# A change to a kernel

A Trainium2 kernel in raw Bass. Each change is traced through the code before it is run; then its result is given, and at the end why.

## The inputs

From the reference program:

~~~python
kernel_name = 'mk_adj_ffn_d1_adj_r2_bfab72'
_drawn_inputs = setup_inputs
def setup_inputs(seed: int=0):
    np.random.seed(seed)
    _w = jnp.asarray
    def _rec_inputs():
        import jax
        import jax.numpy as jnp
        _gk = jax.random.key(seed)
        x = -0.0002422 + 1 * jax.random.normal(jax.random.fold_in(_gk, 1), (16, 512, 512), jnp.float32)
        _a = jax.random.bernoulli(jax.random.fold_in(_gk, 2), 0.00390625, (16, 512, 512))
        adj = _a.astype(jnp.int32)
        return (x, adj)
    x, adj = _rec_inputs()
    def _L0_gnn_setup():
        import jax, jax.numpy as jnp
        import numpy as np
        IN_DIM = 512
        OUT_DIM = 512
        BATCH = 128
        NUM_OBJS = 100
        key = jax.random.key(seed)
        k1, k2, k3, k4, k5 = jax.random.split(key, 5)
        stdv = 1.0 / np.sqrt(OUT_DIM)
        feature = jax.random.normal(k1, (BATCH, NUM_OBJS, IN_DIM), dtype=jnp.float32)
        graph = jax.random.randint(k2, (BATCH, NUM_OBJS, NUM_OBJS), 0, 2, dtype=jnp.int32)
        weight = jax.random.uniform(k3, (IN_DIM, OUT_DIM), dtype=jnp.float32, minval=-stdv, maxval=stdv)
        wq = jax.random.uniform(k4, (IN_DIM, OUT_DIM), dtype=jnp.float32, minval=-stdv, maxval=stdv)
        wk = jax.random.uniform(k5, (IN_DIM, OUT_DIM), dtype=jnp.float32, minval=-stdv, maxval=stdv)
        return {'feature': feature, 'graph': graph, 'weight': weight, 'wq': wq, 'wk': wk}
    _L0_gnn_all = _L0_gnn_setup()
    _L0_gnn_in = {k: v for k, v in _L0_gnn_all.items() if k in ('weight', 'wq', 'wk')}
    del _L0_gnn_all
    def _L0_ffn_setup():
        import jax, jax.numpy as jnp
        import numpy as np
        D_MODEL = 512
        N_EXPERTS = 8
        CAPACITY = 256
        TOP_K = 2
        BATCH, SEQ = (4, 1024)
        key = jax.random.key(seed)
        k1, k2, k3, k4 = jax.random.split(key, 4)
        x = jax.random.normal(k1, (BATCH, SEQ, D_MODEL), dtype=jnp.float32)
        Wg = jax.random.normal(k2, (D_MODEL, N_EXPERTS), dtype=jnp.float32) * 0.02
        W1 = jax.random.normal(k3, (N_EXPERTS, D_MODEL, CAPACITY), dtype=jnp.float32) * 0.02
        W2 = jax.random.normal(k4, (N_EXPERTS, CAPACITY, D_MODEL), dtype=jnp.float32) * 0.02
        return {'x': x, 'Wg': Wg, 'W1': W1, 'W2': W2}
    _L0_ffn_all = _L0_ffn_setup()
    _L0_ffn_in = {k: v for k, v in _L0_ffn_all.items() if k in ('Wg', 'W1', 'W2')}
    del _L0_ffn_all
    return {'x': x, 'adj': adj, 'L0_gnn_weight': _L0_gnn_in['weight'], 'L0_gnn_wq': _L0_gnn_in['wq'], 'L0_gnn_wk': _L0_gnn_in['wk'], 'L0_ffn_Wg': _L0_ffn_in['Wg'], 'L0_ffn_W1': _L0_ffn_in['W1'], 'L0_ffn_W2': _L0_ffn_in['W2']}
def setup_inputs(seed=0):
    import zlib
    import numpy as np
    out = dict(_drawn_inputs(seed))
    spreads = {}
    factors = {}
    for name, (base, spread) in spreads.items():
        noise = np.random.default_rng([zlib.crc32(name.encode()), seed]).standard_normal(out[name].shape)
        drawn = base * np.exp(spread * noise) if base else spread * noise
        out[name] = jnp.asarray(drawn.astype(out[name].dtype))
    for name, factor in factors.items():
        out[name] = (out[name] * factor).astype(out[name].dtype)
    return out
~~~

## The kernel

This version passes the check below. Parts that the changes do not touch are left out, as marked.

~~~python
from contextlib import ExitStack
import concourse.bass as bass
from concourse import mybir
F32 = mybir.dt.float32
F16 = mybir.dt.float16
I32 = mybir.dt.int32
U32 = mybir.dt.uint32
ALU = mybir.AluOpType
ACT = mybir.ActivationFunctionType
AX = mybir.AxisListType.X
RMAX = bass.bass_isa.ReduceOp.max
P = 128
EPS = 1e-5
SX = 2.0 ** 8
SW = 2.0 ** 8
TO32 = 2.0 ** -11
TO_Y = 1.0 / (32.0 * SW)
# ... lines 18 to 20 left out
def build_program(nc, x, adj, weight, wq, wk, Wg, W1, W2, out):
    B, N, D = x.shape
    E, _, C = W1.shape
    JT = N // P
    KT = D // P
    CT = C // P
    T = B * N
    TILES = B * JT
    ROWS = 256
    SUB = ROWS // P
# ... lines 31 to 40 stand in the diff
    out_v = out.rearrange("b (p j) d -> b p (j d)", j=JT)
    out_rows = out.rearrange("b n d -> (b n) d")
    w1_v = W1.rearrange("e (k p) c -> e p k c", p=P)
    w2_v = W2.rearrange("e (k p) d -> e p k d", p=P)
    with ExitStack() as ctx:
        def sb(name, shape, dt):
            return ctx.enter_context(nc.sbuf_tensor(name, shape, dt))
# ... lines 48 to 51 left out
        ident = sb("ident", [P, P], F32)
        ident16 = sb("ident16", [P, P], F16)
        before = sb("before", [P, P], F16)
        ones16 = sb("ones16", [P, P], F16)
        minus_half = sb("minus_half", [P, JT], F32)
        expert_iota = sb("expert_iota", [P, E], F32)
        WM = sb("WM", [P, 2, KT, D], F16)
        WV = sb("WV", [P, 2, KT, D], F16)
# ... lines 60 to 66 left out
        XBUF = sb("XBUF", [P, RING * SUB * WIDE], F32)
# ... lines 68 to 70 left out
        XN = sb("XN", [P, JT, D], F32)
# ... lines 72 to 76 left out
        RL = sb("RL", [P, 2, N], F32)
# ... lines 78 to 94 left out
        slotf = sb("slotf", [P, 2, JT], F32)
        R = sb("R", [P, E], F32)
# ... lines 97 to 102 stand in the diff
        dump = sb("dump", [P, 1], F32)
        pos0 = sb("pos0", [P, 2, E], F32)
        dpos = sb("dpos", [P, 2, E], F32)
        bad = sb("bad", [P, 2, E], F32)
        total1 = sb("total1", [P, 1], F32)
        cnti = sb("cnti", [P, E], I32)
        ntile = sb("ntile", [P, E], F32)
        tend = sb("tend", [P, E], F32)
        tstart = sb("tstart", [P, E], F32)
        tile_iota = sb("tile_iota", [P, NF], F32)
        TAB = sb("TAB", [P, 2, NT], I32)
        padrow = sb("padrow", [P, 2, E], I32)
        iota_p = sb("iota_p", [P, 2, E], F32)
# ... lines 116 to 118 left out
        to_y = sb("to_y", [P, E], F32)
# ... lines 120 to 144 left out
        eebits = sb("eebits", [P, 2 * E], I32)
        eibits = sb("eibits", [P, 1], I32)
        esc = sb("esc", [P, 1], F32)
        ACC = [pb(f"ACC{j}", [P, 512], F32) for j in range(4)]
        TX = [pb(f"TX{j}", [P, 512], F32) for j in range(2)]
# ... lines 150 to 176 left out
        s_xtl = sem("s_xtl")
        s_mk = sem("s_mk")
        s_mtp = sem("s_mtp")
        s_mkt = sem("s_mkt")
# ... lines 181 to 196 left out
        s_res = sem("s_res")
        s_x1 = sem("s_x1_stored")
# ... lines 199 to 202 left out
        s_x2h = sem("s_x2h")
        s_x2p = sem("s_x2p")
        s_x2t = sem("s_x2t")
        s_x2l = sem("s_x2l")
# ... lines 207 to 215 left out
        s_row = sem("s_row")
        s_pick = sem("s_pick")
        s_slot = sem("s_slot")
        s_sc2 = [sem(f"s_scat{i}") for i in range(2)]
        s_tab = sem("s_tab")
        s_pad = sem("s_pad")
        s_pad_at = sem("s_pad_at")
        s_xf = [sem(f"s_xf{i}") for i in range(RING)]
        s_fp = sem("s_fp")
        s_fh = sem("s_fh")
        s_fl = sem("s_fl")
        s_wx = sem("s_wx")
        s_fr = sem("s_fr")
        s_hp = sem("s_hp")
        s_hh = sem("s_hh")
        s_hl = sem("s_hl")
        s_yp = sem("s_yp")
# ... lines 233 to 237 left out
        s_g0 = sem("s_g0")
        s_ea = sem("s_ea")
        s_eg = sem("s_eg")
        s_es = sem("s_es")
        s_eh = sem("s_eh")
        s_el = sem("s_el")
        WQR = PR[:, :, :, :].rearrange("p a j n -> p (a j n)").bitcast(F32)
        WKR = TT[:, :, :, :].rearrange("p a j n -> p (a j n)").bitcast(F32)
        WVR = VV[:, :, :, :].rearrange("p a j n -> p (a j n)").bitcast(F32)
# ... lines 247 to 253 stand in the diff
        HH = RL[:, :, :].rearrange("p a n -> p (a n)").bitcast(F16).rearrange("p (b a n) -> p b a n", b=2, a=2)
        YF = XTH[:, :, :, :].rearrange("p a j n -> p (a j n)").bitcast(F32).rearrange(
            "p (b s d) -> p b s d", b=2, s=SUB)
        HB = [ACC[0], ACC[1]]
        YB = [[ACC[2], ACC[3]], [MT, RB]]
        WX = WV[:, :, :, :].rearrange("p a k n -> p (a k n)").bitcast(F32)[:, 0:NT * E].rearrange(
            "p (t e) -> p t e", e=E)
        scratch = WM[:, :, :, :].rearrange("p a k n -> p (a k n)").bitcast(F32)
        past, pastn = [scratch[:, a * NF * E:(a + 1) * NF * E].rearrange("p (t e) -> p t e", e=E) for a in range(2)]
# ... lines 263 to 271 stand in the diff
        def tokens(par):
            return X2S[:, par, :, :].bitcast(I32)[:, :, D:D + 1]
        def Xt(par, j):
            return X[:, par, j * D:(j + 1) * D]
        @block.sync
        def _(sp):
            def load_x(b, par, first=False):
                if not first:
                    sp.wait_ge(s_x2h, 4 * (b - 1))
                    settle(sp)
                    sp.wait_ge(s_x1, 16 * (b - 1))
# ... lines 283 to 291 left out
            def load_adj(b, first=False):
# ... lines 293 to 295 left out
                sp.dma_start(ADJ[:, :], adj_v[b]).then_inc(s_adj, 16)
# ... lines 297 to 303 left out
            sp.dma_start(wg_raw[:, :].rearrange("p (k e) -> p k e", k=KT),
                         Wg.rearrange("(k p) e -> p k e", p=P)).then_inc(s_wg, 16)
            load_adj(0, first=True)
# ... lines 307 to 312 stand in the diff
                    load_adj(b + 2)
                if not (last and par == 1):
# ... lines 315 to 320 stand in the diff
            graph(0, 0)
            graph(0, 1)
            graph(1, 0)
            graph(1, 1)
            with sp.Fori(2, B // 2 - 1) as i:
                graph(i, 0)
# ... lines 327 to 347 stand in the diff
            with sp.Fori(NF // RING, NT // RING) as i:
                for q in range(RING):
                    load_rows(RING * i + q, q)
        @block.gpsimd
        def _(pool):
            pool.memset(ident[:, :], 0.0).then_inc(s_const, 1)
            pool.memset(ones16[:, :], 1.0).then_inc(s_const, 1)
            pool.memset(X2S[:, :, :, D:WIDE], 0.0).then_inc(s_const, 1)
# ... lines 356 to 407 left out
            def scatter(r, par):
                pool.wait_ge(s_slot, 2 * (r + 1))
                settle(pool)
                pool.wait_ge(s_gate, 6 * (r + 1))
                settle(pool)
                for j in range(JT):
                    for c in range(2):
                        pool.indirect_dma_start(
                            out=sorted_x, out_offset=bass.IndirectOffsetOnAxis(ap=slot[:, par, c, j:j + 1], axis=0),
                            in_=X2S[:, par, j, :], in_offset=None).then_inc(s_sc2[par], 16)
# ... lines 418 to 439 left out
            with pool.Fori(2, B // 2 - 1) as i:
                graph(i, 0)
                graph(i, 1)
            graph(B // 2 - 1, 0, last=True)
# ... lines 444 to 450 stand in the diff
                        out=sorted_x, out_offset=bass.IndirectOffsetOnAxis(ap=padrow[:, h, e:e + 1], axis=0),
                        in_=pad_rows[:, h, :], in_offset=None).then_inc(s_pad, 16)
            def add_rows(n, q, first=False):
                pool.wait_ge(s_y0, n + 1)
                pool.wait_ge(s_y1, n + 1)
                if not first:
                    pool.wait_ge(s_add[1 - q % 2], 16 * (n - q % 2) + (0 if q % 2 == 0 else 32))
                settle(pool)
                for s in range(SUB):
                    pool.indirect_dma_start(
# ... lines 461 to 472 stand in the diff
                pool.wait_ge(s_add[par], 32 * (NT // 2))
        @block.scalar
        def _(act):
            for t in range(0, 8, 2):
                act.wait_ge(s_wtp, t + 1)
                dst = (WQT if t < 4 else WKT)[:, (t % 4) * D:(t % 4 + 1) * D]
                act.activation(dst, BANKS[t % 6][:, :], ACT.Copy).then_inc(s_wta, 1)
# ... lines 480 to 488 left out
            def xt_high(b, par, tiles=range(JT)):
                for j in tiles:
                    act.wait_ge(s_xtp, 4 * b + j + 1)
                    act.activation(XTH[:, par, :, j * P:(j + 1) * P],
                                   TX[j % 2][:, :].rearrange("p (k n) -> p k n", k=KT), ACT.Copy).then_inc(s_xth, 1)
            def mask_t(b, halves=range(2)):
                for h in halves:
                    act.wait_ge(s_mtp, 2 * b + h + 1)
                    act.activation(MKT[:, 2 * h:2 * h + 2, :].rearrange("p j n -> p (j n)"), MASKB[h],
                                   ACT.Copy).then_inc(s_mkt, 1)
            def x2_t(r, j):
                act.wait_ge(s_x2p, 4 * r + j + 1)
                if not isinstance(r, int) or r > 0 or j >= 2:
                    act.wait_ge(s_lg, 4 * r + j - 1)
                act.activation(X2T[:, j % 2, 0:KT, :], TX[j % 2][:, :].rearrange("p (k n) -> p k n", k=KT),
                               ACT.Copy).then_inc(s_x2t, 1)
# ... lines 505 to 510 stand in the diff
                act.activation(WM[:, 0, k, :], ACC[k][:, :], ACT.Copy, scale=wsc[:, 0:1]).then_inc(s_whi, 1)
            for k in range(KT):
                act.activation(WV[:, 0, k, :], WVR[:, k * D:(k + 1) * D], ACT.Copy, scale=wsc[:, 1:2]).then_inc(s_whi, 1)
# ... lines 514 to 517 left out
            def graph(i, par, last=False):
                b = 2 * i + par
                front = not (last and par == 1)
# ... lines 521 to 548 left out
                for j in range(JT):
# ... lines 550 to 555 left out
                    act.activation(VV[:, 0, j, :], ACC[j][:, :], ACT.Copy, scale=TO32).then_inc(s_vh, 1)
                if routed:
                    gate(b - 1)
                if front:
                    xt_high(b + 1, 1 - par, [0, 1])
# ... lines 561 to 566 stand in the diff
            graph(1, 1)
            with act.Fori(2, B // 2 - 1) as i:
                graph(i, 0)
# ... lines 570 to 586 stand in the diff
                act.wait_ge(s_fr, 3 * (n + 1))
# ... lines 588 to 599 stand in the diff
                    if not (last and q == RING - 1):
                        rows_high(n + 1, (q + 1) % 2)
                    hidden(n, q % 2)
                    result(n - 1, (q - 1) % RING)
# ... lines 604 to 608 left out
        def _(dve):
# ... lines 610 to 692 left out
            def x2_low(r, j):
                dve.wait_ge(s_x2t, 4 * r + j + 1)
                dve.tensor_tensor(X2T[:, j % 2, KT:2 * KT, :], TX[j % 2][:, :].rearrange("p (k n) -> p k n", k=KT),
                                  X2T[:, j % 2, 0:KT, :], ALU.subtract).then_inc(s_x2l, 1)
# ... lines 697 to 721 left out
            ef = ebits[:, :].bitcast(F32)
# ... lines 723 to 726 left out
            for k in range(KT):
# ... lines 728 to 730 left out
                dve.scalar_tensor_tensor(out=WM[:, 1, k, :], in0=ACC[k][:, :], scalar=wsc[:, 0:1],
                                         in1=WM[:, 0, k, :], op0=ALU.mult, op1=ALU.subtract).then_inc(s_wlo, 1)
            for k in range(KT):
                dve.wait_ge(s_whi, KT + k + 1)
                dve.scalar_tensor_tensor(out=WV[:, 1, k, :], in0=WVR[:, k * D:(k + 1) * D], scalar=wsc[:, 1:2],
                                         in1=WV[:, 0, k, :], op0=ALU.mult, op1=ALU.subtract).then_inc(s_wlo, 1)
            dve.wait_ge(s_whi, 2 * KT + 1)
            dve.scalar_tensor_tensor(out=WG[:, 1, :, :].rearrange("p k e -> p (k e)"), in0=wg_raw[:, :],
# ... lines 739 to 744 stand in the diff
            largest(0)
            def graph(i, par, last=False):
                b = 2 * i + par
                front = not (last and par == 1)
                routed = not isinstance(b, int) or b > 0
                def weight_scale():
                    dve.wait_ge(s_eg, b + 1)
                    dve.tensor_scalar(emx[:, :], emxa[:, :], 2.0 ** -60, 2.0 ** 60, ALU.max,
                                      ALU.min).then_inc(s_es, 1)
                    dve.wait_ge(s_es, 4 * b + 1)
# ... lines 755 to 809 left out
                for j in range(JT):
# ... lines 811 to 813 left out
                    if j == 3 and routed:
                        route(b - 1)
                    dve.wait_ge(s_vh, 4 * b + j + 1)
                    dve.scalar_tensor_tensor(out=VV[:, 1, j, :], in0=ACC[j][:, :], scalar=TO32, in1=VV[:, 0, j, :],
# ... lines 818 to 826 stand in the diff
                    if j == 1 and routed:
                        place(b - 1, 1 - par, i - 1 + par)
                    if j == 2 and front:
# ... lines 830 to 835 left out
            with dve.Fori(2, B // 2 - 1) as i:
                graph(i, 0)
# ... lines 838 to 916 stand in the diff
                    dve.wait_ge(s_y0, n - RING + 1)
                    dve.wait_ge(s_add[q % 2], 16 * (n - RING - q % 2) + 32)
                settle(dve)
                dve.tensor_copy(token[:, q, :].unsqueeze(2), XF[:, q, :, :].bitcast(I32)[:, :, D:D + 1]).then_inc(s_fr, 1)
                dve.tensor_tensor(gsel[:, q, :, :], XF[:, q, :, D + 1:D + 1 + E],
                                  WX[:, bass.ds(n, 1), :].broadcast_to([P, SUB, E]), ALU.mult).then_inc(s_fr, 1)
                dve.wait_ge(s_fr, 3 * n + 2)
                settle(dve)
                dve.tensor_reduce(fr[:, q, :], gsel[:, q, :, :], AX, ALU.add).then_inc(s_fr, 1)
            def result(n, q, again=True):
                if again:
                    dve.wait_ge(s_add[q % 2], 16 * (n - q % 2))
                dve.wait_ge(s_fr, 3 * (n + 1))
# ... lines 930 to 943 stand in the diff
                        rows_low(n + 1, (q + 1) % 2)
# ... lines 945 to 951 stand in the diff
        @block.tensor
        def _(pe):
            def product(bank, left, right, terms, arrive=None):
                last = None
                for k in range(terms):
                    if arrive is not None:
                        arrive(k)
                    for n, (a, c) in enumerate(((0, 0), (0, 1), (1, 0))):
                        last = pe.matmul(bank, left(a, k), right(c, k), start=(k == 0 and n == 0),
# ... lines 961 to 983 left out
            def xt(b, tiles=range(JT)):
                for j in tiles:
# ... lines 986 to 992 left out
                    for k in range(KT):
                        mm = pe.transpose(TX[j % 2][:, k * P:(k + 1) * P], XN[:, j, k * P:(k + 1) * P], ident[:, :])
                    mm.then_inc(s_xtp, 1)
            def mask_t(b, halves=range(2)):
                pe.wait_ge(s_mk, b + 1)
                cols = MK[:, :].rearrange("p (n m j) -> p n j m", n=JT, j=JT)
                for h in halves:
                    if h == 1:
                        pe.wait_ge(s_xtl, 4 * (b + 1))
                    for j in range(2):
                        for n in range(JT):
                            o = j * N + n * P
                            mm = pe.transpose(MASKB[h][:, o:o + P], cols[:, n, 2 * h + j, :], ident16[:, :])
                    mm.then_inc(s_mtp, 1)
            def x2_t(r, par, j, b=None):
                pe.wait_ge(s_x2h, 4 * r + j + 1)
                if j >= 2:
                    pe.wait_ge(s_x2l, 4 * r + j - 1)
                elif b is not None:
                    pe.wait_ge(s_xtl, 4 * b + 3 + j)
# ... lines 1013 to 1019 stand in the diff
            def logits(r, j):
                pe.wait_ge(s_x2l, 4 * r + j + 1)
                if j == 0 and (not isinstance(r, int) or r > 0):
                    pe.wait_ge(s_lgc, r)
                    pe.wait_ge(s_row, 2 * r)
                product(RB[:, j * E:(j + 1) * E], lambda a, k: X2T[:, j % 2, a * KT + k, :],
                        lambda c, k: WG[:, c, k, :], KT).then_inc(s_lg, 1)
            def positions(r):
                pe.wait_ge(s_ohs, r + 1)
                out0 = 64
                pe.matmul(RB[:, out0:out0 + JT * E], before[:, :], OHS[:, :, :].rearrange("p j e -> p (j e)"),
                          start=True, stop=False, skip_group_check=True)
                for j in range(JT):
                    for later in range(j + 1, JT + 1):
# ... lines 1034 to 1039 stand in the diff
            def graph(i, par, last=False):
                b = 2 * i + par
                front = not (last and par == 1)
                XA = (XTH[:, par], XTL[:, par])
                pe.wait_ge(s_xtl, 4 * (b + 1))
                for j in range(JT):
                    if isinstance(b, int) and b == 0:
                        pass
                    else:
                        pe.wait_ge(s_res, 4 * b - 3 + j)
# ... lines 1050 to 1075 left out
                for j in range(JT):
# ... lines 1077 to 1079 left out
                    if j == 0 and front:
                        xt(b + 1, [2, 3])
                    if j == 0 and routed:
# ... lines 1083 to 1088 stand in the diff
            graph(1, 1)
            with pe.Fori(2, B // 2 - 1) as i:
                graph(i, 0)
# ... lines 1092 to 1113 stand in the diff
                if not isinstance(n, int) or n > 1:
                    pe.wait_ge(s_hl, n - 1)
                settle(pe)
                W = (W1H, W1L)
                w = e * (KT * C)
                for m in range(CT):
                    mm = product(HB[par][:, m * ROWS:(m + 1) * ROWS],
                                 lambda a, k: W[a][:, :, :].rearrange("p e n -> p (e n)")[
                                     :, bass.ds(w + (k * C + m * P), P)],
                                 lambda c, k: XFT[:, par, c, k, :], KT)
                mm.then_inc(s_hp, 1)
            def expert_out(n, q, e):
                par = q % 2
                pe.wait_ge(s_hh, n + 1)
                pe.wait_ge(s_hl, n + 1)
                W = (W2H, W2L)
                w = e * (CT * D)
                for s in range(SUB):
                    if not isinstance(n, int) or n > 1:
                        pe.wait_ge((s_y0, s_y1)[s], n - 1)
                    product(YB[par][s][:, :],
                            lambda a, m: HH[:, par, a, m * ROWS + s * P:m * ROWS + (s + 1) * P],
                            lambda c, m: W[c][:, :, :].rearrange("p e n -> p (e n)")[:, bass.ds(w + m * D, D)],
# ... lines 1137 to 1155 stand in the diff
_OUTS = [((16, 512, 512), 'float32')]
def kernel(**inputs):
# ... lines 1158 to 1174 left out
~~~

## The check

Each version is built for the chip and then run in the instruction-level simulator with its race detector on. The run must end, and the outputs must be finite and agree with the reference within bounds. A version can fail by a data race, a semaphore race, a deadlock, NaN or inf, wrong values, a read of memory that it has not written, or a refusal by the build. The simulator fills memory that was never written with NaN and refuses most reads of bytes that still belong to an earlier tile. The race detector takes semaphore waits and drains, with what follows from them, as order. Queue order serves between TensorE's matmuls and transposes, except in the row-tile case below; on another engine it does not order a compute instruction's write after an earlier compute instruction's read, whatever the distance. It also counts as data races, when nothing orders them, two engines on one PSUM bank and 32-partition quadrant, reads included; two matmuls from different row tiles of one tiling mode into one bank and quadrant; and two Pool instructions in which different Q7 cores both read or both write the same 16 partitions, the cores being counted from each operand's start partition. A wait on an engine's compute instruction covers its earlier compute instructions. Most reads of SBUF or PSUM bytes last written under another tensor's name are refused, padding included.

## Change 1, to the kernel above

~~~diff
--- before.py
+++ after.py
@@ -31,10 +31,12 @@
     REGION = T + ROWS
     NF = 2 * T // ROWS
     NT = NF + E
+    EARLY = 8
     RING = 4
     META = 16
     WIDE = D + META
     assert JT == 4 and KT == 4 and CT == 2 and E == 8 and B % 2 == 0 and NF % RING == 0 and E % RING == 0
+    assert EARLY == 2 * RING and (2 * (T - 2 * N) - E * (ROWS - 1)) // ROWS >= EARLY
     sorted_x = nc.dram_tensor("sorted_x", [E * REGION + P, WIDE], F32).ap()
     x_v = x.rearrange("b (p j) d -> b p (j d)", j=JT)
     adj_v = adj.rearrange("b (p j) m -> b p (j m)", j=JT)
@@ -97,6 +99,8 @@
         base = sb("base", [P, E], F32)
         earlier = sb("earlier", [P, E, E], F32)
         cnt = sb("cnt", [P, E], F32)
+        taken = sb("taken", [P, E], F32)
+        rest = sb("rest", [P, E], F32)
         few = sb("few", [P, E], F32)
         oh0 = sb("oh0", [P, 2, E], F32)
         cex0 = sb("cex0", [P, 2, E], F32)
@@ -247,7 +251,7 @@
         WQT = W2H[:, E - 4:E, :].rearrange("p e n -> p (e n)").bitcast(F32)
         WKT = W2L[:, E - 4:E, :].rearrange("p e n -> p (e n)").bitcast(F32)
         BANKS = ACC + TX
-        X = XBUF[:, 0:2 * JT * D].rearrange("p (b n) -> p b n", b=2)
+        X = XBUF[:, :].rearrange("p (b n) -> p b n", b=2)[:, :, 0:JT * D]
         XF = XBUF[:, :].rearrange("p (q s n) -> p q s n", q=RING, s=SUB)
         XFT = XN[:, :, :].rearrange("p j d -> p (j d)").bitcast(F16).rearrange(
             "p (b a k n) -> p b a k n", b=2, a=2, k=KT)
@@ -263,9 +267,10 @@
         tin, tex, tst, trow, valid = [scratch[:, (2 * E + a) * NF:(2 * E + a + 1) * NF] for a in range(5)]
         tmpee = scratch[:, (2 * E + 6) * NF:(2 * E + 6) * NF + E * E].rearrange("p (a b) -> p a b", b=E)
         MASKB = [MT[:, :].bitcast(F16), TX[0][:, :].bitcast(F16)]
-        N_TAB = 20
+        N_EARLY = 22
+        N_TAB = N_EARLY + 23
         N_PAD = 9
-        N_WX = 8
+        N_WX = 5
         block = ctx.enter_context(nc.Block())
         def settle(engine):
             engine.sem_inc(s_passed, 1)
@@ -307,6 +312,15 @@
             load_x(1, 1, first=True)
             sp.dma_start(wraw[:, :].rearrange("p (k c) -> p k c", k=KT), w1_v[0]).then_inc(s_wr, 16)
             load_adj(1)
+            def load_rows(n, q, free=True):
+                row = sp.value_load(TAB[0:1, 1, bass.ds(n, 1)], min_val=0, max_val=E * REGION - ROWS)
+                if free:
+                    sp.wait_ge(s_fp, SUB * (n - RING + 1))
+                    settle(sp)
+                    sp.wait_ge(s_fr, 3 * (n - RING + 1))
+                    settle(sp)
+                src = sorted_x[bass.ds(row, ROWS), :].rearrange("(s p) n -> p s n", s=SUB)
+                sp.dma_start(XF[:, q], src).then_inc(s_xf[q], 16)
             def graph(i, par, last=False):
                 b = 2 * i + par
                 if not last:
@@ -315,6 +329,14 @@
                     if not (isinstance(b, int) and b == 0):
                         load_x(b + 1, 1 - par)
                     load_weights(i + par, 1 - par, b + 1)
+                if last and par == 1:
+                    sp.wait_ge(s_x2h, 4 * (B - 1))
+                    sp.wait_ge(s_x1, 16 * (B - 1))
+                    sp.wait_ge(s_tab, N_EARLY)
+                    for h in range(2):
+                        sp.wait_ge(s_sc2[h], 2 * JT * 16 * (B // 2 - 1))
+                    load_rows(0, 0, free=False)
+                    load_rows(1, 1, free=False)
                 sp.wait_ge(s_res, 4 * (b + 1))
                 settle(sp)
                 sp.dma_start(out_v[b], X[:, par, :]).then_inc(s_x1, 16)
@@ -327,21 +349,14 @@
                 graph(i, 1)
             graph(B // 2 - 1, 0, last=True)
             graph(B // 2 - 1, 1, last=True)
-            def load_rows(n, q, free=True):
-                row = sp.value_load(TAB[0:1, 1, bass.ds(n, 1)], min_val=0, max_val=E * REGION - ROWS)
-                if free:
-                    sp.wait_ge(s_fp, SUB * (n - RING + 1))
-                    settle(sp)
-                    sp.wait_ge(s_fr, 3 * (n - RING + 1))
-                    settle(sp)
-                src = sorted_x[bass.ds(row, ROWS), :].rearrange("(s p) n -> p s n", s=SUB)
-                sp.dma_start(XF[:, q], src).then_inc(s_xf[q], 16)
+            sp.wait_ge(s_x2h, 4 * B)
+            sp.wait_ge(s_x1, 16 * B)
+            for n in range(2, EARLY):
+                load_rows(n, n % RING, free=n >= RING)
             for par in range(2):
                 sp.wait_ge(s_sc2[par], 2 * JT * 16 * (B // 2))
             sp.wait_ge(s_tab, N_TAB)
-            for q in range(RING):
-                load_rows(q, q, free=False)
-            with sp.Fori(1, NF // RING) as i:
+            with sp.Fori(EARLY // RING, NF // RING) as i:
                 for q in range(RING):
                     load_rows(RING * i + q, q)
             sp.wait_ge(s_pad, 2 * E * 16)
@@ -444,7 +459,6 @@
             graph(B // 2 - 1, 1, last=True)
             layernorm_scale(B - 1, 1)
             rows(B - 1, 1, B // 2 - 1)
-            scatter(B - 1, 1)
             def pad(e):
                 for h in range(2):
                     pool.indirect_dma_start(
@@ -461,12 +475,15 @@
                         out=out_rows, out_offset=bass.IndirectOffsetOnAxis(ap=token[:, q, s:s + 1], axis=0),
                         in_=YF[:, q % 2, s, :], in_offset=None, compute_op=ALU.add).then_inc(s_add[q % 2], 16)
             pool.wait_ge(s_x1, 16 * B)
-            for n in range(E):
-                add_rows(n, n % RING, first=n == 0)
-                if n == 0:
-                    pool.wait_ge(s_pad_at, N_PAD)
-                pad(n)
-            with pool.Fori(E // RING, NT // RING) as i:
+            add_rows(0, 0, first=True)
+            scatter(B - 1, 1)
+            for n in range(1, RING):
+                add_rows(n, n)
+            pool.wait_ge(s_pad_at, N_PAD)
+            for e in range(E):
+                add_rows(RING + e, e % RING)
+                pad(e)
+            with pool.Fori((RING + E) // RING, NT // RING) as i:
                 for q in range(RING):
                     add_rows(RING * i + q, q)
             for par in range(2):
@@ -505,6 +522,11 @@
             def gate(r):
                 act.wait_ge(s_dl, r + 1)
                 act.activation(gx[:, :], DL[:, :], ACT.Exp, scale=k_gate[:, 0:1]).then_inc(s_gexp, 1)
+            def rows_high(n, par):
+                for s in range(SUB):
+                    act.wait_ge(s_fp, SUB * n + s + 1)
+                    act.activation(XFT[:, par, 0, :, s * P:(s + 1) * P],
+                                   TX[s][:, :].rearrange("p (k n) -> p k n", k=KT), ACT.Copy).then_inc(s_fh, 1)
             xn_tiles(0, 0)
             act.wait_ge(s_sc, 4)
             for k in range(KT):
@@ -561,6 +583,8 @@
                     mask_t(b + 1, [0])
                     xt_high(b + 1, 1 - par, [2, 3])
                     mask_t(b + 1, [1])
+                else:
+                    rows_high(0, 0)
             graph(0, 0)
             graph(0, 1)
             graph(1, 0)
@@ -570,17 +594,9 @@
                 graph(i, 1)
             graph(B // 2 - 1, 0, last=True)
             graph(B // 2 - 1, 1, last=True)
-            for j in range(JT):
-                x2_t(B - 1, j)
-            gate(B - 1)
             def hidden(n, par):
                 act.wait_ge(s_hp, n + 1)
                 act.activation(HH[:, par, 0, :], HB[par][:, :], ACT.Relu).then_inc(s_hh, 1)
-            def rows_high(n, par):
-                for s in range(SUB):
-                    act.wait_ge(s_fp, SUB * n + s + 1)
-                    act.activation(XFT[:, par, 0, :, s * P:(s + 1) * P],
-                                   TX[s][:, :].rearrange("p (k n) -> p k n", k=KT), ACT.Copy).then_inc(s_fh, 1)
             def result(n, q, again=True):
                 if again:
                     act.wait_ge(s_add[q % 2], 16 * (n - q % 2))
@@ -588,12 +604,22 @@
                 act.wait_ge(s_yp, 2 * n + 1)
                 act.activation(YF[:, q % 2, 0, :], YB[q % 2][0][:, :], ACT.Copy,
                                scale=fr[:, q, 0:1]).then_inc(s_y0, 1)
-            rows_high(0, 0)
-            for n in range(RING):
-                rows_high(n + 1, (n + 1) % 2)
-                hidden(n, n % 2)
-                if n > 0:
-                    result(n - 1, n - 1, again=n > 2)
+            rows_high(1, 1)
+            hidden(0, 0)
+            hidden(1, 1)
+            x2_t(B - 1, 0)
+            x2_t(B - 1, 1)
+            result(0, 0, again=False)
+            x2_t(B - 1, 2)
+            x2_t(B - 1, 3)
+            rows_high(2, 0)
+            gate(B - 1)
+            hidden(2, 0)
+            rows_high(3, 1)
+            hidden(3, 1)
+            rows_high(4, 0)
+            result(1, 1, again=False)
+            result(2, 2)
             def tiles(i, last=False):
                 for q in range(RING):
                     n = RING * i + q
@@ -739,6 +765,100 @@
                                      scalar=wsc[:, 2:3], in1=WG[:, 0, :, :].rearrange("p k e -> p (k e)"),
                                      op0=ALU.mult, op1=ALU.subtract).then_inc(s_wlo, 1)
             xt_low(0, 0)
+            def rows_low(n, par):
+                for s in range(SUB):
+                    dve.wait_ge(s_fh, SUB * n + s + 1)
+                    dve.tensor_tensor(XFT[:, par, 1, :, s * P:(s + 1) * P],
+                                      TX[s][:, :].rearrange("p (k n) -> p k n", k=KT),
+                                      XFT[:, par, 0, :, s * P:(s + 1) * P], ALU.subtract).then_inc(s_fl, 1)
+            def chain(signal, count, done=0):
+                at = [done]
+                def step(instruction):
+                    at[0] += 1
+                    assert at[0] <= count
+                    instruction.then_inc(signal, 1)
+                    dve.wait_ge(signal, at[0])
+                return step
+            def over(small, outer):
+                return small[:, :].unsqueeze(1).broadcast_to([P, outer, E])
+            def along(t, count):
+                return t[:, 0:count].unsqueeze(2).broadcast_to([P, count, E])
+            def full_tiles(step):
+                step(dve.tensor_tensor(cnt[:, :], R[:, :], base[:, :], ALU.subtract))
+                step(dve.tensor_copy(cnti[:, :], cnt[:, :]))
+                step(dve.tensor_scalar(cnti[:, :], cnti[:, :], ROWS.bit_length() - 1, None, ALU.logical_shift_right))
+                step(dve.tensor_copy(ntile[:, :], cnti[:, :]))
+            def first_tiles(step):
+                step(dve.tensor_tensor(tmpee[:, :, :], earlier[:, :, :], over(ntile, E), ALU.mult))
+                step(dve.tensor_reduce(tstart[:, :], tmpee[:, :, :], AX, ALU.add))
+                step(dve.tensor_tensor(tend[:, :], tstart[:, :], ntile[:, :], ALU.add))
+            def tiles_experts(step, tiles, count):
+                few_past, few_pastn = past[:, 0:count, :], pastn[:, 0:count, :]
+                step(dve.tensor_tensor(few_past, along(tiles, count), over(tend, count), ALU.is_ge))
+                step(dve.tensor_tensor(few_pastn, few_past, over(ntile, count), ALU.mult))
+                step(dve.tensor_reduce(tex[:, 0:count], few_past, AX, ALU.add))
+                step(dve.tensor_reduce(tst[:, 0:count], few_pastn, AX, ALU.add))
+            def early_table():
+                dve.wait_ge(s_row, 2 * (B - 2))
+                step = chain(s_tab, N_EARLY)
+                full_tiles(step)
+                first_tiles(step)
+                tiles_experts(step, tile_iota, EARLY)
+                step(dve.tensor_tensor(trow[:, 0:EARLY], tile_iota[:, 0:EARLY], tst[:, 0:EARLY], ALU.subtract))
+                step(dve.tensor_scalar(trow[:, 0:EARLY], trow[:, 0:EARLY], float(ROWS), None, ALU.mult))
+                step(dve.scalar_tensor_tensor(out=TAB[:, 1, 0:EARLY], in0=tex[:, 0:EARLY], scalar=float(REGION),
+                                              in1=trow[:, 0:EARLY], op0=ALU.mult, op1=ALU.add))
+                step(dve.tensor_copy(TAB[:, 0, 0:EARLY], tex[:, 0:EARLY]))
+                dve.wait_ge(s_es, 4 * B)
+                ef = eebits[:, :].bitcast(F32)
+                step(dve.tensor_tensor(to_y[:, :], ef[:, 0:E], ef[:, E:2 * E], ALU.mult))
+                step(dve.tensor_scalar(to_y[:, :], to_y[:, :], TO_Y, None, ALU.mult))
+                step(dve.tensor_tensor(past[:, 0:EARLY, :], along(tex, EARLY), over(expert_iota, EARLY), ALU.is_equal))
+                step(dve.tensor_tensor(WX[:, 0:EARLY, :], past[:, 0:EARLY, :], over(to_y, EARLY), ALU.mult))
+                step(dve.tensor_reduce(taken[:, :], past[:, 0:EARLY, :].rearrange("p t e -> p e t"), AX, ALU.add))
+                step(dve.tensor_scalar(rest[:, :], taken[:, :], float(ROWS), None, ALU.mult))
+                step(dve.tensor_tensor(rest[:, :], rest[:, :], base[:, :], ALU.add))
+            def table():
+                dve.wait_ge(s_row, 2 * B)
+                late = NF - EARLY
+                step = chain(s_tab, N_TAB, N_EARLY)
+                full_tiles(step)
+                step(dve.tensor_copy(TAB[:, 0, NF:NT], expert_iota[:, :]))
+                step(dve.scalar_tensor_tensor(out=TAB[:, 1, NF:NT], in0=ntile[:, :], scalar=float(ROWS),
+                                              in1=base[:, :], op0=ALU.mult, op1=ALU.add))
+                step(dve.tensor_tensor(ntile[:, :], ntile[:, :], taken[:, :], ALU.subtract))
+                first_tiles(step)
+                step(dve.tensor_scalar(total1[:, :], tend[:, E - 1:E], -1.0, None, ALU.add))
+                step(dve.tensor_scalar(tin[:, 0:late], tile_iota[:, 0:late], total1[:, 0:1], None, ALU.min))
+                tiles_experts(step, tin, late)
+                step(dve.tensor_tensor(trow[:, 0:late], tin[:, 0:late], tst[:, 0:late], ALU.subtract))
+                step(dve.tensor_tensor(past[:, 0:late, :], along(tex, late), over(expert_iota, late), ALU.is_equal))
+                step(dve.tensor_tensor(pastn[:, 0:late, :], past[:, 0:late, :], over(rest, late), ALU.mult))
+                step(dve.tensor_reduce(tst[:, 0:late], pastn[:, 0:late, :], AX, ALU.add))
+                step(dve.scalar_tensor_tensor(out=TAB[:, 1, EARLY:NF], in0=trow[:, 0:late], scalar=float(ROWS),
+                                              in1=tst[:, 0:late], op0=ALU.mult, op1=ALU.add))
+                step(dve.tensor_copy(TAB[:, 0, EARLY:NF], tex[:, 0:late]))
+            def padding():
+                dve.wait_ge(s_g0, 2)
+                step = chain(s_pad_at, N_PAD)
+                step(dve.tensor_scalar(dump[:, :], iota_p[:, 0, 0:1], float(E * REGION), None, ALU.add))
+                step(dve.tensor_scalar(few[:, :], cnt[:, :], float(ROWS), None, ALU.is_lt))
+                step(dve.tensor_tensor(bad[:, :, :], oh0[:, :, :], over(few, 2), ALU.mult))
+                step(dve.tensor_tensor(dpos[:, :, :], cex0[:, :, :], over(few, 2), ALU.mult))
+                step(dve.tensor_tensor(pos0[:, :, :], iota_p[:, :, :], dpos[:, :, :], ALU.subtract))
+                step(dve.tensor_tensor(pos0[:, :, :], pos0[:, :, :], over(R, 2), ALU.add))
+                step(dve.tensor_scalar(dpos[:, :, :], pos0[:, :, :], -1.0, dump[:, 0:1], ALU.mult, ALU.add))
+                step(dve.tensor_tensor(dpos[:, :, :], dpos[:, :, :], bad[:, :, :], ALU.mult))
+                step(dve.tensor_tensor(padrow[:, :, :], pos0[:, :, :], dpos[:, :, :], ALU.add))
+            def factor_table():
+                late = NF - EARLY
+                step = chain(s_wx, N_WX)
+                step(dve.tensor_scalar(valid[:, 0:late], tile_iota[:, 0:late], total1[:, 0:1], None, ALU.is_le))
+                step(dve.tensor_tensor(past[:, 0:late, :], past[:, 0:late, :], along(valid, late), ALU.mult))
+                step(dve.tensor_tensor(WX[:, EARLY:NF, :], past[:, 0:late, :], over(to_y, late), ALU.mult))
+                step(dve.tensor_tensor(tmpee[:, :, :], expert_iota[:, :].unsqueeze(2).broadcast_to([P, E, E]),
+                                       over(expert_iota, E), ALU.is_equal))
+                step(dve.tensor_tensor(WX[:, NF:NT, :], tmpee[:, :, :], over(to_y, E), ALU.mult))
             def largest(b):
                 dve.wait_ge(s_wr, 16 * (b + 1))
                 dve.tensor_reduce(emx[:, :], wraw[:, :], AX, ALU.max, apply_absolute_value=True).then_inc(s_ea, 1)
@@ -818,9 +938,13 @@
                                              op0=ALU.mult, op1=ALU.subtract).then_inc(s_vl, 1)
                 if front:
                     xt_low(b + 1, 1 - par, [0, 1])
+                else:
+                    early_table()
                 for j in range(JT):
                     if j == 1 and front:
                         xt_low(b + 1, 1 - par, [2, 3])
+                    if j == 2 and not front:
+                        rows_low(0, 0)
                     dve.wait_ge(s_op, 4 * b + j + 1)
                     dve.scalar_tensor_tensor(out=Xt(par, j), in0=ACC[j][:, :], scalar=g_res[:, 0:1], in1=Xt(par, j),
                                              op0=ALU.mult, op1=ALU.add).then_inc(s_res, 1)
@@ -838,79 +962,10 @@
                 graph(i, 1)
             graph(B // 2 - 1, 0, last=True)
             graph(B // 2 - 1, 1, last=True)
-            for j in range(JT):
-                x2_low(B - 1, j)
-            route(B - 1)
-            place(B - 1, 1, B // 2 - 1)
-            def chain(signal, count):
-                done = [0]
-                def step(instruction):
-                    done[0] += 1
-                    assert done[0] <= count
-                    instruction.then_inc(signal, 1)
-                    dve.wait_ge(signal, done[0])
-                return step
-            def over(small, outer):
-                return small[:, :].unsqueeze(1).broadcast_to([P, outer, E])
-            dve.wait_ge(s_row, 2 * B)
-            step = chain(s_tab, N_TAB)
-            step(dve.tensor_tensor(cnt[:, :], R[:, :], base[:, :], ALU.subtract))
-            step(dve.tensor_copy(cnti[:, :], cnt[:, :]))
-            step(dve.tensor_scalar(cnti[:, :], cnti[:, :], ROWS.bit_length() - 1, None, ALU.logical_shift_right))
-            step(dve.tensor_copy(ntile[:, :], cnti[:, :]))
-            step(dve.tensor_tensor(tmpee[:, :, :], earlier[:, :, :], over(ntile, E), ALU.mult))
-            step(dve.tensor_reduce(tstart[:, :], tmpee[:, :, :], AX, ALU.add))
-            step(dve.tensor_tensor(tend[:, :], tstart[:, :], ntile[:, :], ALU.add))
-            step(dve.tensor_scalar(total1[:, :], tend[:, E - 1:E], -1.0, None, ALU.add))
-            step(dve.tensor_scalar(tin[:, :], tile_iota[:, :], total1[:, 0:1], None, ALU.min))
-            step(dve.tensor_tensor(past[:, :, :], tin[:, :].unsqueeze(2).broadcast_to([P, NF, E]), over(tend, NF),
-                                   ALU.is_ge))
-            step(dve.tensor_tensor(pastn[:, :, :], past[:, :, :], over(ntile, NF), ALU.mult))
-            step(dve.tensor_reduce(tex[:, :], past[:, :, :], AX, ALU.add))
-            step(dve.tensor_reduce(tst[:, :], pastn[:, :, :], AX, ALU.add))
-            step(dve.tensor_tensor(trow[:, :], tin[:, :], tst[:, :], ALU.subtract))
-            step(dve.tensor_scalar(trow[:, :], trow[:, :], float(ROWS), None, ALU.mult))
-            step(dve.scalar_tensor_tensor(out=trow[:, :], in0=tex[:, :], scalar=float(REGION), in1=trow[:, :],
-                                          op0=ALU.mult, op1=ALU.add))
-            step(dve.tensor_copy(TAB[:, 0, 0:NF], tex[:, :]))
-            step(dve.tensor_copy(TAB[:, 1, 0:NF], trow[:, :]))
-            step(dve.tensor_copy(TAB[:, 0, NF:NT], expert_iota[:, :]))
-            step(dve.scalar_tensor_tensor(out=TAB[:, 1, NF:NT], in0=ntile[:, :], scalar=float(ROWS), in1=base[:, :],
-                                          op0=ALU.mult, op1=ALU.add))
-            dve.wait_ge(s_g0, 2)
-            step = chain(s_pad_at, N_PAD)
-            step(dve.tensor_scalar(dump[:, :], iota_p[:, 0, 0:1], float(E * REGION), None, ALU.add))
-            step(dve.tensor_scalar(few[:, :], cnt[:, :], float(ROWS), None, ALU.is_lt))
-            step(dve.tensor_tensor(bad[:, :, :], oh0[:, :, :], over(few, 2), ALU.mult))
-            step(dve.tensor_tensor(dpos[:, :, :], cex0[:, :, :], over(few, 2), ALU.mult))
-            step(dve.tensor_tensor(pos0[:, :, :], iota_p[:, :, :], dpos[:, :, :], ALU.subtract))
-            step(dve.tensor_tensor(pos0[:, :, :], pos0[:, :, :], over(R, 2), ALU.add))
-            step(dve.tensor_scalar(dpos[:, :, :], pos0[:, :, :], -1.0, dump[:, 0:1], ALU.mult, ALU.add))
-            step(dve.tensor_tensor(dpos[:, :, :], dpos[:, :, :], bad[:, :, :], ALU.mult))
-            step(dve.tensor_tensor(padrow[:, :, :], pos0[:, :, :], dpos[:, :, :], ALU.add))
-            ef = eebits[:, :].bitcast(F32)
-            step = chain(s_wx, N_WX)
-            step(dve.tensor_tensor(to_y[:, :], ef[:, 0:E], ef[:, E:2 * E], ALU.mult))
-            step(dve.tensor_scalar(to_y[:, :], to_y[:, :], TO_Y, None, ALU.mult))
-            step(dve.tensor_tensor(past[:, :, :], tex[:, :].unsqueeze(2).broadcast_to([P, NF, E]),
-                                   over(expert_iota, NF), ALU.is_equal))
-            step(dve.tensor_scalar(valid[:, :], tile_iota[:, :], total1[:, 0:1], None, ALU.is_le))
-            step(dve.tensor_tensor(past[:, :, :], past[:, :, :], valid[:, :].unsqueeze(2).broadcast_to([P, NF, E]),
-                                   ALU.mult))
-            step(dve.tensor_tensor(WX[:, 0:NF, :], past[:, :, :], over(to_y, NF), ALU.mult))
-            step(dve.tensor_tensor(tmpee[:, :, :], expert_iota[:, :].unsqueeze(2).broadcast_to([P, E, E]),
-                                   over(expert_iota, E), ALU.is_equal))
-            step(dve.tensor_tensor(WX[:, NF:NT, :], tmpee[:, :, :], over(to_y, E), ALU.mult))
             def hidden(n, par):
                 dve.wait_ge(s_hh, n + 1)
                 dve.scalar_tensor_tensor(out=HH[:, par, 1, :], in0=HB[par][:, :], scalar=0.0, in1=HH[:, par, 0, :],
                                          op0=ALU.max, op1=ALU.subtract).then_inc(s_hl, 1)
-            def rows_low(n, par):
-                for s in range(SUB):
-                    dve.wait_ge(s_fh, SUB * n + s + 1)
-                    dve.tensor_tensor(XFT[:, par, 1, :, s * P:(s + 1) * P],
-                                      TX[s][:, :].rearrange("p (k n) -> p k n", k=KT),
-                                      XFT[:, par, 0, :, s * P:(s + 1) * P], ALU.subtract).then_inc(s_fl, 1)
             def factors(n, q, turn):
                 dve.wait_ge(s_xf[q], turn)
                 if not isinstance(n, int) or n >= RING:
@@ -930,14 +985,28 @@
                 dve.wait_ge(s_yp, 2 * n + 2)
                 dve.tensor_scalar(YF[:, q % 2, 1, :], YB[q % 2][1][:, :], fr[:, q, 1:2], None,
                                   ALU.mult).then_inc(s_y1, 1)
-            rows_low(0, 0)
-            for n in range(RING):
-                rows_low(n + 1, (n + 1) % 2)
-                hidden(n, n % 2)
-                if n > 0:
-                    result(n - 1, n - 1, again=n > 2)
-                factors(n, n, 16)
-            def tiles(i, last=False):
+            rows_low(1, 1)
+            hidden(0, 0)
+            hidden(1, 1)
+            x2_low(B - 1, 0)
+            x2_low(B - 1, 1)
+            factors(0, 0, 16)
+            result(0, 0, again=False)
+            x2_low(B - 1, 2)
+            x2_low(B - 1, 3)
+            route(B - 1)
+            rows_low(2, 0)
+            hidden(2, 0)
+            rows_low(3, 1)
+            place(B - 1, 1, B // 2 - 1)
+            hidden(3, 1)
+            rows_low(4, 0)
+            factors(1, 1, 16)
+            result(1, 1, again=False)
+            factors(2, 2, 16)
+            result(2, 2)
+            factors(3, 3, 16)
+            def tiles(i, last=False, between=(None,) * RING):
                 for q in range(RING):
                     n = RING * i + q
                     if not (last and q == RING - 1):
@@ -945,7 +1014,10 @@
                     hidden(n, q % 2)
                     result(n - 1, (q - 1) % RING)
                     factors(n, q, 16 * (i + 1))
-            with dve.Fori(1, NT // RING - 1) as i:
+                    if between[q]:
+                        between[q]()
+            tiles(1, between=(table, padding, factor_table, None))
+            with dve.Fori(2, NT // RING - 1) as i:
                 tiles(i)
             tiles(NT // RING - 1, last=True)
             result(NT - 1, RING - 1)
@@ -1013,7 +1085,7 @@
                     if j == 0:
                         pe.wait_ge(s_mkt, 2 * (b + 1))
                 else:
-                    pe.wait_ge(s_mkt, 2 * B)
+                    pe.wait_ge(s_fl, SUB * 2)
                 for k in range(KT):
                     mm = pe.transpose(TX[j % 2][:, k * P:(k + 1) * P], X2S[:, par, j, k * P:(k + 1) * P], ident[:, :])
                 mm.then_inc(s_x2p, 1)
@@ -1034,6 +1106,14 @@
                         mm = pe.matmul(RB[:, out0 + later * E:out0 + (later + 1) * E], ones16[:, :], OHS[:, j, :],
                                        start=False, stop=(j == JT - 1), skip_group_check=True)
                 mm.then_inc(s_pos, 1)
+            def rows_t(n, q, turn):
+                pe.wait_ge(s_xf[q], turn)
+                for s in range(SUB):
+                    if not isinstance(n, int) or n > 0:
+                        pe.wait_ge(s_fl, SUB * (n - 1) + s + 1)
+                    for k in range(KT):
+                        mm = pe.transpose(TX[s][:, k * P:(k + 1) * P], XF[:, q, s, k * P:(k + 1) * P], ident[:, :])
+                    mm.then_inc(s_fp, 1)
             xt(0)
             mask_t(0)
             pe.wait_ge(s_wlo, 2 * KT + 1)
@@ -1083,6 +1163,11 @@
                         positions(b - 1)
                     if j == 1 and front:
                         mask_t(b + 1, [1])
+                    if j == 2 and not front:
+                        pe.wait_ge(s_xtl, 4 * B)
+                        pe.wait_ge(s_mkt, 2 * B)
+                        pe.wait_ge(s_x2l, 4 * (B - 1))
+                        rows_t(0, 0, 16)
             graph(0, 0)
             graph(0, 1)
             graph(1, 0)
@@ -1092,22 +1177,6 @@
                 graph(i, 1)
             graph(B // 2 - 1, 0, last=True)
             graph(B // 2 - 1, 1, last=True)
-            for j in range(JT):
-                x2_t(B - 1, 1, j)
-                logits(B - 1, j)
-            positions(B - 1)
-            pe.wait_ge(s_x2l, 4 * B)
-            pe.wait_ge(s_el, B)
-            pe.wait_ge(s_row, 2 * B)
-            pe.wait_ge(s_tab, N_TAB)
-            def rows_t(n, q, turn):
-                pe.wait_ge(s_xf[q], turn)
-                for s in range(SUB):
-                    if not isinstance(n, int) or n > 0:
-                        pe.wait_ge(s_fl, SUB * (n - 1) + s + 1)
-                    for k in range(KT):
-                        mm = pe.transpose(TX[s][:, k * P:(k + 1) * P], XF[:, q, s, k * P:(k + 1) * P], ident[:, :])
-                    mm.then_inc(s_fp, 1)
             def hidden(n, q, e):
                 par = q % 2
                 pe.wait_ge(s_fl, SUB * (n + 1))
@@ -1137,19 +1206,44 @@
                             CT).then_inc(s_yp, 1)
             def expert(n):
                 return pe.value_load(TAB[0:1, 0, bass.ds(n, 1)], min_val=0, max_val=E - 1)
-            def tiles(i, first=False, last=False):
-                es = [None if first else expert(RING * i - 1)] + [expert(RING * i + q) for q in range(RING)]
+            def tiles(i, last=False):
+                es = [expert(RING * i + q) for q in range(-1, RING)]
                 for q in range(RING):
                     n = RING * i + q
                     if not (last and q == RING - 1):
                         rows_t(n + 1, (q + 1) % RING, 16 * (i + 1) + (16 if q == RING - 1 else 0))
                     hidden(n, q, es[q + 1])
-                    if not (first and q == 0):
-                        expert_out(n - 1, (q - 1) % RING, es[q])
+                    expert_out(n - 1, (q - 1) % RING, es[q])
                 return es[RING]
-            rows_t(0, 0, 16)
-            tiles(0, first=True)
-            with pe.Fori(1, NT // RING - 1) as i:
+            pe.wait_ge(s_el, B)
+            pe.wait_ge(s_tab, N_EARLY)
+            e0, e1, e2, e3 = [expert(n) for n in range(RING)]
+            rows_t(1, 1, 16)
+            pe.wait_ge(s_res, 4 * (B - 1) + 2)
+            hidden(0, 0, e0)
+            hidden(1, 1, e1)
+            x2_t(B - 1, 1, 0)
+            x2_t(B - 1, 1, 1)
+            pe.wait_ge(s_res, 4 * B)
+            expert_out(0, 0, e0)
+            logits(B - 1, 0)
+            logits(B - 1, 1)
+            x2_t(B - 1, 1, 2)
+            x2_t(B - 1, 1, 3)
+            logits(B - 1, 2)
+            logits(B - 1, 3)
+            rows_t(2, 2, 16)
+            hidden(2, 2, e2)
+            rows_t(3, 3, 16)
+            positions(B - 1)
+            hidden(3, 3, e3)
+            rows_t(4, 0, 32)
+            pe.wait_ge(s_row, 2 * B)
+            expert_out(1, 1, e1)
+            expert_out(2, 2, e2)
+            tiles(1)
+            pe.wait_ge(s_tab, N_TAB)
+            with pe.Fori(2, NT // RING - 1) as i:
                 tiles(i)
             expert_out(NT - 1, RING - 1, tiles(NT // RING - 1, last=True))
 _INS = ['x', 'adj', 'L0_gnn_weight', 'L0_gnn_wq', 'L0_gnn_wk', 'L0_ffn_Wg', 'L0_ffn_W1', 'L0_ffn_W2']
~~~

### Trace

1. Hunks in diff order.
   - EARLY = 8 and an assert on it.
   - New [P, E] tensors `taken` and `rest`.
   - X par 1 moves to the second half of XBUF.
   - N_EARLY = 22, N_TAB = N_EARLY + 23, N_WX = 5.
   - SP: `load_rows` moves up. Tiles 0 and 1 load inside the last graph, 2 to 7 after it, and the rest after `wait_ge(s_tab, N_TAB)`.
   - Pool: `add_rows(0)` runs before `scatter(B - 1, 1)`. The pads shift to after tile 3.
   - ACT: `rows_high(0, 0)` runs in the last graph, with a hand-written order for tiles 0 to 4.
   - DVE: table helpers, `early_table` in the last graph, and `table`, `padding` and `factor_table` between the tiles of turn 1.
   - PE: `rows_t(0)` at j == 2 of the last graph, a hand-written order, `tiles(1)`, a wait on s_tab, then the loop from 2.

2. Sizes: B=16, N=512, T=8192, ROWS=256, NF=64, NT=72. The assert gives (2*(8192-1024) - 8*255)//256 = (14336-2040)//256 = 48 >= 8, and 8 == 2*RING. XBUF holds 4*2*528 = 4224 floats. X par 0 is 0..2047 and X par 1 is 2112..4159. XF slots 0 and 1 are 0..2111, so they overlap par 0 only; slots 2 and 3 overlap par 1 only. The added tensors are 64 bytes per partition.

3. Does loading slots 0 and 1 overwrite a live X par 0? Batch 14 is its last user. SP waits for `s_x2h, 4 * (B - 1)` = 60 and `s_x1, 16 * (B - 1)` = 240, the same pair that protects `load_x`. Slots 2 and 3 follow `s_x1, 16 * B`, after batch 15 is stored. Closed.

4. Are the early rows in DRAM? `early_table` waits for s_row 28, the counts of 14 batches. SP waits for 2*4*16*7 = 896 on each s_sc2, which is seven scatters of each parity and covers batches 0 to 13. The lines that update R are left out, so whether batch 14's update could meet these reads cannot be tested here.

5. Scratch over WM and WX over WV: `early_table` comes after the loop that waits for s_vh up to 4*15+4, and ACT produced those from completed V products. PE has therefore finished with WV, and with WM before it. Closed.

6. TX in the last graph: `rows_t(0)` waits for s_xtl 64, s_mkt 32 and s_x2l 60, so the x, mask and x2 readers are done. Later `x2_t(15, 0)` waits for s_fl 4, which comes from `rows_low(1)`. `rows_t(2)` is behind `logits(B - 1, 3)`, which waited for s_x2l 64. The banks pass over in order.

7. ACC banks: `hidden(0)` and `hidden(1)` write ACC0 and ACC1 after s_res 62, and `expert_out(0)` writes ACC2 and ACC3 after s_res 64. `expert_out(1)` uses MT and RB after s_row 32. For XFT parity 0, `rows_high(2, 0)` follows ACT's `hidden(0, 0)`, which waited for s_hp 1. These close.

8. Does the hand order block? PE: rows_t(1), hidden 0 and 1, x2_t 0 and 1, expert_out(0), logits, x2_t 2 and 3, rows_t(2). DVE: rows_low(1), hidden 0 and 1, x2_low 0 and 1, factors(0), result(0), x2_low 2 and 3, route, rows_low(2). rows_t(2) needs s_fl 4 and slot 2, and both exist before route. positions(15) follows rows_t(3), whose s_fl 6 comes from rows_low(2), ahead of place. Load 4 needs s_fp 2 and s_fr 3, given by factors(0). Load 7 needs s_fr 12, given by factors(3). No cycle is visible here.

9. Chain counts. `step` does `at[0] += 1`, asserts `at[0] <= count`, increments by 1 and waits for its own value. The assert catches too many steps and never too few.
   - early_table: full_tiles 4, first_tiles 3 (7), tiles_experts 4 (11), trow two (13), TAB two (15), to_y two (17), past 18, WX 19, taken 20, rest two (22). It matches N_EARLY.
   - padding: dump, few, bad, dpos, pos0, pos0, dpos, dpos, padrow = 9. It matches.
   - factor_table: valid, past, WX, tmpee, WX = 5. It matches.

10. The late table starts from 22 and has to reach N_TAB = 45. full_tiles: cnt, cnti, shift, ntile = 26. TAB[:, 0, NF:NT] = 27. TAB[:, 1, NF:NT] = 28. ntile minus taken = 29. first_tiles: tmpee, tstart, tend = 32. total1 = 33. tin = 34. tiles_experts: few_past, few_pastn, tex, tst = 38. trow = 39. past = 40. pastn = 41. tst = 42. TAB[:, 1, EARLY:NF] = 43. TAB[:, 0, EARLY:NF] = 44. That is 22 steps, not 23.

11. Is the counting method sound? The removed code under the old N_TAB = 20 gives 4 + 3 + total1, tin, past, pastn, tex, tst (13) + trow three (16) + TAB four (20), exactly 20. The method agrees with the passing constant, so the shortfall of one is real. Every printed use of s_tab as an increment goes through these two chains, so its final value is 44.

12. Who waits for 45? SP does `sp.wait_ge(s_tab, N_TAB)` before loading tile 8, and PE waits for it after `tiles(1)`. In PE's `tiles(1)` at q = 3, `rows_t(8, 0, 48)` waits for s_xf[0] at 48. Tiles 0 and 4 give 32, and tile 8's load is behind SP's wait for 45. PE stops there, and ACT and DVE stop in turn at tile 8's s_fp and s_fh, with pool at s_y0. Nothing adds another increment to s_tab.

13. Does an earlier stall hide this? Pool's wait for s_pad_at 9 comes after add_rows(3). DVE's result(3) needs s_add[1] 32 from add_rows(1), and result(4) needs s_add[0] 64 from tiles 0 and 2. padding is then reached and pool goes on. The run gets as far as tile 8.

14. Weighing: the missing twenty-third step stops SP and PE on every schedule. The left-out R update in step 4 is only a possible race. The forecast is a hang on s_tab, at 44 while 45 is awaited.

Verdict before the run: it deadlocks (chance of passing: 3 in 100).

### Result

The version failed with a data race.

~~~text
RaceCondition: Single-core race (core 0)
WRITE(RL) without proper synchronization with prior op READ(RL) which is PE instruction #4982, but this WRITE is only synchronized with PE instructions through #4972.
Prior Instruction I-7775 :  PE Matmult out=[dt.float32@MT_set:[[512, 128], [1, 512]]] in=[dt.float16@W2L_set:R[PE_tmp_7773][[8192, 128], [1, 512]], dt.float16@RL_set+1024:[[2048, 128], [1, 128]]] start_tensor_calc=False stop_tensor_calc=False tile_size=(128, 128) tile_position=(0, 0) 
Current Instruction I-2125 : ACT Activation wait:S[s_hp]>=4 out=[dt.float16@RL_set+1024:[[2048, 128], [1, 512]]] in=[dt.float32@ACC1_set:[[512, 128], [1, 512]], 0, 1, 0] func=ActivationFunctionType.Relu  update:S[s_hh]++1
~~~

## Trying a fix

ACT instruction I-2125, with `s_hp` >= 4, is `hidden(3, 1)`: it writes tile 3's rectified rows into HH parity 1, which lies in RL from float16 element 1024. The PE read I-7775 takes that half as its left operand, uses W2L and writes MT, so it belongs to `expert_out(1, 1, e1)`. In the new PE order that call follows `hidden(3, 3, e3)`. The fourth s_hp therefore covers PE only through #4972, before read #4982, and tile 3 may replace tile 1 early. A repair can put tile 1's output products ahead of the products that signal s_hp 4. Moving them with their `s_row` wait does this for both ACT and DVE, whose write follows s_hh 4, and restores the order of `tiles`. An extra wait on ACT would also do, but would leave that inverted order. Step 10's count is a separate fault ahead: 22 late steps, not 23.

~~~diff
--- before.py
+++ after.py
@@ -269,5 +269,5 @@
         MASKB = [MT[:, :].bitcast(F16), TX[0][:, :].bitcast(F16)]
         N_EARLY = 22
-        N_TAB = N_EARLY + 23
+        N_TAB = N_EARLY + 22
         N_PAD = 9
         N_WX = 5
@@ -1237,8 +1237,8 @@
             rows_t(3, 3, 16)
             positions(B - 1)
+            pe.wait_ge(s_row, 2 * B)
+            expert_out(1, 1, e1)
             hidden(3, 3, e3)
             rows_t(4, 0, 32)
-            pe.wait_ge(s_row, 2 * B)
-            expert_out(1, 1, e1)
             expert_out(2, 2, e2)
             tiles(1)
~~~

s_hp 4 now comes after every tile 1 read of HH, and `expert_out(2, 2, e2)` still precedes `hidden(4)`. The earlier wait for s_row 32 should not block: DVE's `place` precedes its `hidden(3, 1)`, and ACT's gate is earlier too. N_TAB becomes 44, which the late table reaches, so tile 8 can load. The remaining risk is the late table, padding and factor code, which the failed run may not have reached, and the left-out lines of place and route. Chance of passing: 82 in 100.

The patched version passed the check.

The run bears out both hunks together: no race is reported on `HH`, and the waits for `N_TAB`, now 44, are met. Neither hunk was run alone, and the patched version was not run on a chip. The patch cures the fault. It gives up one overlap: PE's `hidden(3, 3, e3)` and `rows_t(4, 0, 32)` now stand behind the wait for `s_row` 32. The lines that raise `s_row` are left out. The rest of the change stays.

## Why change 1 failed

The rule comes from the code and the check: the wait before a rewrite must cover the last reader of the old values. Before the change, `tiles` put `expert_out(n - 1)` ahead of `hidden(n + 1)` on PE, so `s_hp` n + 2 covered those reads.

The second fault has its own rule: a wait must not ask for more than the program's increments supply. `chain` asserts only an upper limit, so it lets a constant that is one too large pass.

A chip could be harmed: the Trainium skill's big-picture page says engines synchronise only through semaphores, and in the failing version PE still has `rows_t(4)` and the wait for `s_row` ahead of the reads while ACT is free to write.

The trace in hindsight. Step 7 went wrong by omission. It checked ACC, MT, RB and XFT, wrote "These close", and never visited `HH`, another buffer with two slots. Step 8 walked the hand order only for blocking and stopped before asking what PE's late `expert_out(1)` still reads. Step 13 asked about "an earlier stall", not an earlier race, so step 14 ranked the hang first. Its close, "The run gets as far as tile 8", and the forecast of a hang in step 14 did not hold: the check failed the version on the race at tile 3.

The arithmetic of steps 9 to 12 holds on recount: 4 + 1 + 1 + 1 + 3 + 1 + 1 + 4 + 6 = 22 late steps, so `s_tab` ends at 44 under a wait for 45. That hang is a second real fault in the failing version, reached only at tile 8, after the race at tile 3. The patched version does not have it: `N_TAB = N_EARLY + 22`. The hang itself was not run.

To carry over. When a software-pipelined loop is unrolled by hand and a consumer is delayed past later producers, recheck every two-slot buffer: the wait before each rewrite must cover the last read of the tile two earlier. Check this before ranking a later deadlock first.
